# A change to a kernel

A Trainium2 kernel in raw Bass. Each change is traced through the code before it is run; then its result is given, and at the end why.

## The inputs

From the reference program:

~~~python
kernel_name = 'mk_seq_preln_d1_jaxref_r8_be46c2'
~~~

The reference program's inputs, by name, type and shape:

~~~text
L0_attn_x: float32 [16, 256, 128]
L0_attn_ln1_g: float32 [128]
L0_attn_ln1_b: float32 [128]
L0_attn_Wk: float32 [128, 128]
L0_attn_Wv: float32 [128, 128]
L0_attn_Wr: float32 [128, 128]
L0_attn_Wo: float32 [128, 128]
L0_attn_time_decay: float32 [128]
L0_attn_time_first: float32 [128]
L0_attn_mix_k: float32 [128]
L0_attn_mix_v: float32 [128]
L0_attn_mix_r: float32 [128]
L0_attn_ln2_g: float32 [128]
L0_attn_ln2_b: float32 [128]
L0_attn_Wfk: float32 [128, 512]
L0_attn_Wfv: float32 [512, 128]
L0_attn_Wfr: float32 [128, 128]
L0_ffn_w12: float32 [8, 512, 128]
L0_ffn_w3: float32 [8, 128, 256]
L0_ffn_gate_w: float32 [8, 128]
~~~

## The kernel

This version passes the check below.

~~~python
import concourse.bass as bass
from concourse import mybir
from concourse.alu_op_type import AluOpType as ALU
from contextlib import ExitStack
F32 = mybir.dt.float32
I32 = mybir.dt.int32
U32 = mybir.dt.uint32
ACT = mybir.ActivationFunctionType
B, L, D = 16, 256, 128
P = 128
TOKENS = B * L
TILES = TOKENS // P
TPC = 4
CT = TPC * P
BPC = CT // L
CHUNKS = TILES // TPC
FFN = 4 * D
FB = FFN // P
E, H = 8, 256
LN_EPS = 1e-5
WKV_EPS = 1e-8
VEC = {n: i for i, n in enumerate(
    ["ln1_g", "ln1_b", "mix_k", "mix_v", "mix_r", "ln2_g", "ln2_b", "time_decay", "time_first"])}
WOFF = {}
_at = 0
for _n, _w in [("Wk", D), ("Wv", D), ("Wr", D), ("Wo", D), ("Wfr", D), ("Wfk", FFN), ("Wfv", FFN), ("gate", E)]:
    WOFF[_n] = (_at, _at + _w)
    _at += _w
WCOLS = _at
TOPK = 2
ROW = D + 2
REGION = TOKENS + P
EW = 2 * H + 2 * D
SLOTS = TOKENS * TOPK // P + E
IDLE = E
RESULTS = TOKENS * TOPK
PAIRS = SLOTS // 2
BUFS = 6
NOWHERE = 2 * RESULTS
def build(nc, x_in, w_in, v_in, experts_in, out):
    ctx = ExitStack()
    with ctx:
        def sb(name, shape, dt=F32):
            return ctx.enter_context(nc.sbuf_tensor(name, shape, dt))
        def bank(name):
            return ctx.enter_context(nc.psum_tensor(name, [P, CT], F32))
        def sem(name):
            return ctx.enter_context(nc.semaphore(name))
        x_all = sb("x_all", [P, TILES, D])
        w_sb = sb("w_sb", [P, WCOLS])
        vec = sb("vec", [P, len(VEC)])
        ident = sb("ident", [P, P])
        decay = sb("decay", [P, CT])
        ew = sb("ew", [P, 2])
        neg_half = sb("neg_half", [P, 2, TILES])
        st1 = sb("st1", [P, TPC, 6]); mv1 = sb("mv1", [P, TPC, 2]); neg1 = sb("neg1", [P, TILES])
        st2 = sb("st2", [P, TPC, 6]); mv2 = sb("mv2", [P, TPC, 2]); neg2 = sb("neg2", [P, TPC])
        st3 = sb("st3", [P, TPC, 6]); mv3 = sb("mv3", [P, TPC, 2]); taken = sb("taken", [P, 3])
        var1 = sb("var1", [P, 2, TILES]); rs1 = sb("rs1", [P, 2, TILES])
        var2 = sb("var2", [P, TPC]); rs2 = sb("rs2", [P, TPC])
        var3 = sb("var3", [P, TPC]); rs3 = sb("rs3", [P, TPC])
        nm1 = sb("nm1", [P, 2, TILES]); nm2 = sb("nm2", [P, TPC]); held = sb("held", [P, 1]); held2 = sb("held2", [P, 1])
        z1 = sb("z1", [P, TPC, D]); y1 = sb("y1", [P, TPC, D])
        xn = sb("xn", [P, BPC, L + 1])
        rest_mix = sb("rest_mix", [P, 3]); w_mix = sb("w_mix", [P, 3, 2, D]); wfv_half = sb("wfv_half", [P, FFN])
        ek = sb("ek", [P, BPC, L]); ekv = sb("ekv", [P, CT])
        tr = sb("tr", [P, CT]); num = sb("num", [P, CT]); den = sb("den", [P, CT])
        rden = sb("rden", [P, CT]); gated = sb("gated", [P, CT]); rw = sb("rw", [P, CT])
        x2 = sb("x2", [P, TPC, D]); z2 = sb("z2", [P, TPC, D])
        yn = sb("yn", [P, BPC, L + 1]); ysum = sb("ysum", [P, BPC, L])
        trr = sb("trr", [P, CT]); hr = sb("hr", [P, FB, CT]); kk = sb("kk", [P, FB, CT])
        ffn = sb("ffn", [P, CT]); x3 = sb("x3", [P, TPC, D]); xm = sb("xm", [P, TPC, D]); xmT = sb("xmT", [P, CT])
        rows = sb("rows", [P, TPC, TOPK, ROW])
        pad = sb("pad", [P, ROW])
        tri = sb("tri", [P, P]); ones = sb("ones", [P, P])
        rev = sb("rev", [P, TPC, E]); region = sb("region", [P, TPC, E]); ids = sb("ids", [P, TILES, TOPK], I32)
        sc = sb("sc", [P, TPC, E]); eq = sb("eq", [P, TPC, E]); low = sb("low", [P, TPC])
        best = sb("best", [P, TOPK, TPC]); hot = sb("hot", [P, TOPK, TPC, E]); both = sb("both", [P, TPC, E])
        gap = sb("gap", [P, TPC]); egap = sb("egap", [P, TPC]); esum = sb("esum", [P, TPC]); prob = sb("prob", [P, TPC, TOPK])
        seen = sb("seen", [P, E]); chunk_seen = sb("chunk_seen", [P, E])
        spot = sb("spot", [P, TPC, E]); spots = sb("spots", [P, TOPK, TPC, E]); pos = sb("pos", [P, TOPK, TPC], U32)
        total = sb("total", [P, E]); total_i = sb("total_i", [P, E], I32)
        ntile_i = sb("ntile_i", [P, E], I32); ntile = sb("ntile", [P, E]); cum = sb("cum", [P, E])
        ones_e = sb("ones_e", [P, E]); slot_no = sb("slot_no", [P, SLOTS])
        past = sb("past", [P, SLOTS, E]); past_tiles = sb("past_tiles", [P, SLOTS, E])
        slot_e = sb("slot_e", [P, SLOTS]); slot_first = sb("slot_first", [P, SLOTS])
        slot_row = sb("slot_row", [P, SLOTS], I32); slot_w = sb("slot_w", [P, SLOTS], I32)
        pair_slot = sb("pair_slot", [P, BUFS, PAIRS // BUFS]); used = sb("used", [P, BUFS, PAIRS // BUFS])
        rounds_used = sb("rounds_used", [P, BUFS]); last_scatter = sb("last_scatter", [P, BUFS], I32)
        w_exp = sb("w_exp", [P, E * EW])
        xg = [sb(f"xg{n}", [P, 2, ROW]) for n in range(BUFS)]
        xgT = [sb(f"xgT{n}", [P, 2, P]) for n in range(2)]
        w_up = [sb(f"w_up{n}", [P, 2, 2 * H]) for n in range(2)]
        th = sb("th", [P, 2, H]); gate_h = sb("gate_h", [P, 2, H])
        hid = [sb(f"hid{n}", [P, 2, H // P, P]) for n in range(2)]
        yo = [sb(f"yo{n}", [P, 2, D]) for n in range(BUFS)]
        o_all = sb("o_all", [P, TILES, TOPK, D])
        rows_d = nc.dram_tensor("rows_d", [E * REGION + IDLE * P, ROW], F32, kind="Internal").ap()
        res_d = nc.dram_tensor("res_d", [RESULTS, D], F32, kind="Internal").ap()
        p_up = [ctx.enter_context(nc.psum_tensor(f"p_up{n}", [P, 2, CT], F32)) for n in range(2)]
        p_h = [p_up[0][:, 0, :], p_up[0][:, 1, :]]; p_k = p_up[1][:, 0, :]; p_v = p_up[1][:, 1, :]
        p_tr = bank("p_tr"); p_r = bank("p_r"); p_tok = bank("p_tok"); p_f = bank("p_f")
        names = """x_first x_second x_rest weights_in vecs_in zeroed ident_ready halves ew_ready ew2_ready decay_ready
        ln1_stats ln1_moments ln1_var ln1_rstd z1_ready nm1_ready nm2_ready y1_ready z1_T xn_ready
        kvr_done k_done v_done exp_done gate_r ekv_ready num_ready den_ready den_eps rden_ready gated_ready rw_ready
        wo_done x2_ready res_ready ln2_stats ln2_moments ln2_var ln2_rstd z2_ready z2_T yn_ready ysum_ready
        rr_done trr_ready fk_done relu_done kk_ready fv_done ffn_ready x3_ready mix_rest_ready w_mixed
        ln3_stats x3_kept ln3_moments ln3_var ln3_rstd xm_ready xm_T xmT_ready scores_done stored
        pads consts scores_in picking both_ready gap_ready egap_ready
        esum_ready prob1 prob2 chunk_seen_ready seen_ready rank_done spot_ready spots_ready pos_ready rows_copied ids_in
        dispatched idle_filled pad_filled total_done total_int table_steps table_w table_row table_used act_held act_held2 experts_in
        xg_T xgT_ready up_done tanh_ready gate_h_ready hid_ready down_done
        yo_ready""".split() + [f"o_in{c}" for c in range(CHUNKS)] + ["o_add1", "o_add2"]
        names += [f"{n}{b}" for n in ("xg_loaded", "scattered") for b in range(BUFS)]
        S = {n: sem(n) for n in names}
        def W(n):
            a, b = WOFF[n]
            return w_sb[:, a:b]
        def V(n):
            return vec[:, VEC[n]:VEC[n] + 1]
        def after(eng, name, count):
            if isinstance(count, int) and count <= 0:
                return
            eng.wait_ge(S[name], count)
        def upto(count):
            return min(count, CHUNKS) if isinstance(count, int) else count
        LN1_GROUPS = [(0, 1), (1, 2), (2, 5), (5, CHUNKS)]
        def after_ln1(eng, c):
            group = [n for n, (first, last) in enumerate(LN1_GROUPS) if not isinstance(c, int) or first <= c < last][-1]
            eng.wait_ge(S["nm1_ready"], group + 1)
        def tiles_of(c):
            return bass.ds(c * TPC, TPC)
        block = ctx.enter_context(nc.Block())
        def pipeline(eng, steps, count=CHUNKS, unroll=1, held=1):
            lags = [lag for _, lag in steps]
            first, last = min(lags), count - 1 + max(lags)
            lo, hi = max(lags) + held, count - 1 + min(lags)
            hi -= (hi + 1 - lo) % unroll
            def turn(i, known):
                for step, lag in steps:
                    if not isinstance(i, int) or 0 <= i - lag < count:
                        step(i - lag, (known - lag) % unroll)
            for i in range(first, lo):
                turn(i, i)
            with eng.Fori(lo, hi + 2 - unroll, unroll) as i:
                for u in range(unroll):
                    turn(i + u, lo + u)
            for i in range(hi + 1, last + 1):
                turn(i, i)
        def rounds(eng, steps, first_round):
            lags = [lag for _, lag in steps]
            last_round = (PAIRS - 1 + min(lags) - (BUFS - 1)) // BUFS
            def turn(r, u):
                for step, lag in steps:
                    if not isinstance(r, int) or 0 <= r * BUFS + u - lag < PAIRS:
                        off, place = divmod(u - lag, BUFS)
                        step(r * BUFS + (u - lag), r + off, place)
            for i in range(min(lags), first_round * BUFS):
                turn(i // BUFS, i % BUFS)
            with eng.Fori(first_round, last_round + 1) as r:
                for u in range(BUFS):
                    turn(r, u)
            for i in range((last_round + 1) * BUFS, PAIRS + max(lags)):
                turn(i // BUFS, i % BUFS)
        def fill_pads(eng, experts):
            for e in experts:
                n = eng.value_load(total_i[0:1, e:e + 1], min_val=0, max_val=TOKENS)
                eng.dma_start(rows_d[bass.ds(n + e * REGION, P), :], pad[:, :]).then_inc(S["pad_filled"], 16)
        @block.sync
        def _(sp):
            sp.dma_start(x_all[:, 0:TPC, :], x_in[:, 0:TPC, :]).then_inc(S["x_first"], 16)
            sp.dma_start(x_all[:, TPC:2 * TPC, :], x_in[:, TPC:2 * TPC, :]).then_inc(S["x_second"], 16)
            sp.dma_start(x_all[:, 2 * TPC:, :], x_in[:, 2 * TPC:, :]).then_inc(S["x_rest"], 16)
            def keep(c, _):
                after(sp, "x3_ready", c + 1)
                sp.dma_start(x_all[:, tiles_of(c), :], x3[:, :, :]).then_inc(S["x3_kept"], 16)
            pipeline(sp, [(keep, 0)])
            sp.wait_ge(S["total_int"], 1)
            sp.wait_ge(S["pads"], 3)
            fill_pads(sp, range(0, E, 2))
            sp.wait_ge(S["pad_filled"], 16 * E)
            sp.wait_ge(S["idle_filled"], 16)
            sp.wait_ge(S["dispatched"], 16 * TILES * TOPK)
            sp.wait_ge(S["table_row"], 1)
            def load(q, r, u):
                first_row = [nc.values_load(slot_row[0:1, bass.ds(q * 2 + n, 1)], engines=(mybir.EngineType.SP,),
                                            min_val=0, max_val=E * REGION + (IDLE - 1) * P) for n in range(2)]
                after(sp, f"scattered{u}", r * 32)
                for n in range(2):
                    sp.dma_start(xg[u][:, n, :], rows_d[bass.ds(first_row[n], P), :]).then_inc(S[f"xg_loaded{u}"], 16)
            rounds(sp, [(load, 0)], 1)
            sp.wait_ge(S["table_used"], 1)
            written = [nc.values_load(last_scatter[0:1, u:u + 1], engines=(mybir.EngineType.SP,), min_val=32,
                                      max_val=32 * PAIRS // BUFS) for u in range(BUFS)]
            for u in range(BUFS):
                sp.wait_ge(S[f"scattered{u}"], written[u])
            res_v = res_d.rearrange("(p t k) d -> p t k d", p=P, k=TOPK)
            for c in range(CHUNKS):
                sp.dma_start(o_all[:, c * TPC:(c + 1) * TPC, :, :], res_v[:, c * TPC:(c + 1) * TPC, :, :])\
                    .then_inc(S[f"o_in{c}"], 16)
        @block.gpsimd
        def _(pool):
            pool.memset(ident[:, :], 0.0).then_inc(S["zeroed"], 1)
            pool.memset(neg_half[:, :, :], -0.5).then_inc(S["halves"], 1)
            pool.memset(xn[:, :, 0:1], 0.0)
            pool.memset(yn[:, :, 0:1], 0.0)
            pool.memset(decay[:, :], 0.0).then_inc(S["zeroed"], 1)
            pool.wait_ge(S["zeroed"], 2)
            pool.affine_select(out=ident[:, :], in_=ident[:, :], compare_op=ALU.not_equal, fill=1.0, base=0,
                               pattern=[[-1, P]], channel_multiplier=1).then_inc(S["ident_ready"], 1)
            pool.memset(ones[:, :], 1.0).then_inc(S["consts"], 1)
            pool.memset(tri[:, :], 1.0).then_inc(S["consts"], 1)
            pool.memset(pad[:, :], 0.0).then_inc(S["pads"], 1)
            pool.wait_ge(S["pads"], 1)
            pool.memset(pad[:, D:D + 1].bitcast(I32), NOWHERE).then_inc(S["pads"], 1)
            pool.memset(ones_e[:, :], 1.0).then_inc(S["consts"], 1)
            pool.wait_ge(S["consts"], 2)
            pool.affine_select(out=tri[:, :], in_=tri[:, :], compare_op=ALU.is_gt, fill=0.0, base=0,
                               pattern=[[1, P]], channel_multiplier=-1).then_inc(S["consts"], 1)
            small = dict(channel_multiplier=0, allow_small_or_imprecise_dtypes=True)
            pool.iota(rev[:, :, :], pattern=[[0, TPC], [-1, E]], base=E, **small).then_inc(S["consts"], 1)
            pool.iota(region[:, :, :], pattern=[[0, TPC], [REGION, E]], base=0, **small).then_inc(S["consts"], 1)
            pool.iota(slot_no[:, :], pattern=[[1, SLOTS]], base=0, **small).then_inc(S["consts"], 1)
            pool.iota(pair_slot[:, :, :], pattern=[[2, BUFS], [2 * BUFS, PAIRS // BUFS]], base=0, **small).then_inc(S["consts"], 1)
            pool.iota(ids[:, :, :], pattern=[[TOPK, TILES], [1, TOPK]], base=0, channel_multiplier=TILES * TOPK)\
                .then_inc(S["consts"], 1)
            pool.wait_ge(S["pads"], 2)
            pool.memset(pad[:, D + 1:D + 2], 0.0).then_inc(S["pads"], 1)
            pool.wait_ge(S["halves"], 1)
            def ln1_power(n):
                first, last = LN1_GROUPS[n]
                part = slice(first * TPC, last * TPC)
                pool.wait_ge(S["ln1_var"], last)
                pool.tensor_tensor(rs1[:, :, part], var1[:, :, part], neg_half[:, :, part], ALU.pow).then_inc(S["ln1_rstd"], 1)
                pool.wait_ge(S["ln1_rstd"], n + 1)
                pool.tensor_tensor(nm1[:, :, part], rs1[:, :, part],
                                   neg1[:, part].rearrange("p (o t) -> p o t", o=1).to_broadcast([P, 2, (last - first) * TPC]),
                                   ALU.mult).then_inc(S["nm1_ready"], 1)
            for n in range(len(LN1_GROUPS) - 1):
                ln1_power(n)
            def last_ln1_power(c, _):
                if isinstance(c, int) and c == 0:
                    ln1_power(len(LN1_GROUPS) - 1)
            def ln2_power(c, _):
                after(pool, "ln2_var", c + 1)
                after(pool, "z2_ready", c)
                pool.tensor_tensor(rs2[:, :], var2[:, :], neg_half[:, 0, 0:TPC], ALU.pow).then_inc(S["ln2_rstd"], 1)
                after(pool, "ln2_rstd", c + 1)
                pool.tensor_tensor(nm2[:, :], rs2[:, :], neg2[:, :], ALU.mult).then_inc(S["nm2_ready"], 1)
            def add_residual(c, _):
                after(pool, "x2_ready", c + 1)
                pool.tensor_tensor(x_all[:, tiles_of(c), :], x_all[:, tiles_of(c), :], x2[:, :, :], ALU.add)\
                    .then_inc(S["res_ready"], 1)
            def add_ffn(c, _):
                after(pool, "ffn_ready", c + 1)
                after(pool, "res_ready", c + 1)
                after(pool, "x3_kept", 16 * c)
                after(pool, "xm_ready", c)
                pool.tensor_tensor(x3[:, :, :], ffn[:, :].rearrange("p (t d) -> p t d", t=TPC),
                                   x_all[:, tiles_of(c), :], ALU.add).then_inc(S["x3_ready"], 1)
            def shift_sum(c, _):
                after(pool, "yn_ready", c + 1)
                after(pool, "fk_done", FB * c)
                pool.tensor_tensor(ysum[:, :, :], yn[:, :, 1:L + 1], yn[:, :, 0:L], ALU.add)\
                    .then_inc(S["ysum_ready"], 1)
            def ln3_power(c, _):
                after(pool, "ln3_var", c + 1)
                after(pool, "xm_ready", c)
                pool.tensor_tensor(rs3[:, :], var3[:, :], neg_half[:, 0, 0:TPC], ALU.pow).then_inc(S["ln3_rstd"], 1)
            def dispatch(c, tiles):
                if 0 in tiles:
                    after(pool, "rows_copied", c + 1)
                    after(pool, "ids_in", c + 1)
                    after(pool, "prob2", c + 1)
                    after(pool, "pos_ready", c + 1)
                for t in tiles:
                    for k in range(TOPK):
                        pool.indirect_dma_start(
                            out=rows_d[:, :], out_offset=bass.IndirectOffsetOnAxis(ap=pos[:, k, t:t + 1], axis=0),
                            in_=rows[:, t, k, :], in_offset=None, bounds_check=c + E * REGION, oob_is_err=False)\
                            .then_inc(S["dispatched"], 16)
            pipeline(pool, [(ln2_power, 0), (lambda c, _: dispatch(c, [2, 3]), 3), (last_ln1_power, 2), (shift_sum, 0), (add_ffn, 1), (add_residual, 0), (ln3_power, 1), (lambda c, _: dispatch(c, [0, 1]), 2)])
            def scatter(q, r, u):
                after(pool, "yo_ready", q + 1)
                for n in range(2):
                    pool.indirect_dma_start(
                        out=res_d[:, :], out_offset=bass.IndirectOffsetOnAxis(ap=xg[u][:, n, D:D + 1].bitcast(U32), axis=0),
                        in_=yo[u][:, n, :], in_offset=None, bounds_check=q + RESULTS, oob_is_err=False)\
                        .then_inc(S[f"scattered{u}"], 16)
            rounds(pool, [(scatter, 0)], 0)
            for u in range(BUFS):
                pool.wait_ge(S[f"scattered{u}"], 32 * PAIRS // BUFS)
        @block.scalar
        def _(act):
            act.dma_start(vec[:, :], v_in).then_inc(S["vecs_in"], 16)
            act.dma_start(w_sb[:, :], w_in).then_inc(S["weights_in"], 16)
            act.dma_start(w_exp[:, :], experts_in).then_inc(S["experts_in"], 16)
            act.wait_ge(S["pads"], 3)
            act.dma_start(rows_d[E * REGION:, :].rearrange("(k p) w -> p k w", p=P),
                          pad[:, :].rearrange("p (o w) -> p o w", o=1).to_broadcast([P, IDLE, ROW])).then_inc(S["idle_filled"], 16)
            act.wait_ge(S["vecs_in"], 16)
            act.activation(ew[:, 0:1], V("time_decay"), ACT.Exp).then_inc(S["ew_ready"], 1)
            act.wait_ge(S["ew_ready"], 1)
            act.activation(ew[:, 1:2], ew[:, 0:1], ACT.Exp, scale=-1.0).then_inc(S["ew2_ready"], 1)
            act.wait_ge(S["zeroed"], 2)
            act.wait_ge(S["ew2_ready"], 1)
            dv = decay[:, :].rearrange("p (b l) -> p b l", b=BPC)
            act.activation(dv[:, :, 1:L], dv[:, :, 1:L], ACT.Identity, bias=ew[:, 1:2]).then_inc(S["decay_ready"], 1)
            mix = vec[:, VEC["mix_k"]:VEC["mix_k"] + 3]
            act.activation(rest_mix[:, :], mix, ACT.Copy, scale=-1.0, bias=1.0).then_inc(S["mix_rest_ready"], 1)
            act.wait_ge(S["mix_rest_ready"], 1)
            act.wait_ge(S["weights_in"], 16)
            for n, w in enumerate(["Wk", "Wv", "Wr"]):
                act.activation(w_mix[:, n, 0, :], W(w), ACT.Copy, scale=mix[:, n:n + 1])
                act.activation(w_mix[:, n, 1, :], W(w), ACT.Copy, scale=rest_mix[:, n:n + 1]).then_inc(S["w_mixed"], 1)
            act.activation(wfv_half[:, :], W("Wfv"), ACT.Copy, scale=0.5).then_inc(S["w_mixed"], 1)
            def normed_x(c, _):
                after(act, "z1_T", c + 1)
                after(act, "kvr_done", c)
                act.activation(xn[:, :, 1:L + 1], p_tr[:, :].rearrange("p (b l) -> p b l", b=BPC), ACT.Identity,
                               bias=V("ln1_b"), scale=V("ln1_g")).then_inc(S["xn_ready"], 1)
            def first_apply(c, _):
                after_ln1(act, c)
                after(act, "z1_T", c)
                after(act, "act_held", c)
                act.activation(held[:, :], V("mix_k"), ACT.Copy).then_inc(S["act_held"], 1)
                for t in range(TPC):
                    xt = x_all[:, bass.ds(c * TPC + t, 1), :].rearrange("p o d -> p (o d)")
                    last = act.activation(z1[:, t, :], xt, ACT.Identity, scale=rs1[:, 1, bass.ds(c * TPC + t, 1)],
                                          bias=nm1[:, 1, bass.ds(c * TPC + t, 1)])
                last.then_inc(S["z1_ready"], 1)
            def first_norm(c, _):
                after_ln1(act, c)
                after(act, "x2_ready", c)
                after(act, "act_held2", c)
                act.activation(held2[:, :], V("mix_k"), ACT.Copy).then_inc(S["act_held2"], 1)
                for t in range(TPC):
                    xt = x_all[:, bass.ds(c * TPC + t, 1), :].rearrange("p o d -> p (o d)")
                    last = act.activation(y1[:, t, :], xt, ACT.Identity, scale=rs1[:, 0, bass.ds(c * TPC + t, 1)],
                                          bias=nm1[:, 0, bass.ds(c * TPC + t, 1)])
                last.then_inc(S["y1_ready"], 1)
            def second_apply(c, _):
                after(act, "nm2_ready", c + 1)
                after(act, "z2_T", c)
                for t in range(TPC):
                    last = act.activation(z2[:, t, :], x2[:, t, :], ACT.Identity, scale=rs2[:, t:t + 1], bias=nm2[:, t:t + 1])
                last.then_inc(S["z2_ready"], 1)
            def exps(c, _):
                after(act, "k_done", c + 1)
                after(act, "den_ready", c)
                pk = p_k[:, :].rearrange("p (b l) -> p b l", b=BPC)
                act.activation(ek[:, :, 0:1], pk[:, :, 0:1], ACT.Exp, bias=V("time_first"))
                act.activation(ek[:, :, 1:L], pk[:, :, 1:L], ACT.Exp).then_inc(S["exp_done"], 1)
            def tanh_r(c, _):
                after(act, "kvr_done", c + 1)
                after(act, "gated_ready", c)
                act.activation(tr[:, :], p_r[:, :], ACT.Tanh, scale=0.5).then_inc(S["gate_r"], 1)
            def normed_y(c, _):
                after(act, "z2_T", c + 1)
                after(act, "ysum_ready", c)
                after(act, "rr_done", c)
                act.activation(yn[:, :, 1:L + 1], p_tr[:, :].rearrange("p (b l) -> p b l", b=BPC), ACT.Identity,
                               bias=V("ln2_b"), scale=V("ln2_g")).then_inc(S["yn_ready"], 1)
            def gate_y(c, _):
                after(act, "rr_done", c + 1)
                after(act, "ffn_ready", c)
                act.activation(trr[:, :], p_tok[:, :], ACT.Tanh, scale=0.5).then_inc(S["trr_ready"], 1)
            def relu(f):
                def step(c, _):
                    after(act, "fv_done", FB * (c - 1) + f + 1)
                    after(act, "fk_done", FB * c + f + 1)
                    act.activation(hr[:, f, :], p_h[f % 2][:, :], ACT.Relu, scale=0.5).then_inc(S["relu_done"], 1)
                return step
            def square(f):
                def step(c, _):
                    after(act, "relu_done", FB * c + f + 1)
                    act.activation(kk[:, f, :], hr[:, f, :], ACT.Square).then_inc(S["kk_ready"], 1)
                return step
            def normed_m(c, _):
                after(act, "xm_T", c + 1)
                after(act, "scores_done", c)
                act.activation(xmT[:, :], p_tr[:, :], ACT.Copy).then_inc(S["xmT_ready"], 1)
            def copy_rows(c, _):
                after(act, "xm_ready", c + 1)
                after(act, "dispatched", 16 * TPC * TOPK * c)
                act.activation(rows[:, :, :, 0:D], xm[:, :, :].rearrange("p t (o d) -> p t o d", o=1).to_broadcast([P, TPC, TOPK, D]),
                               ACT.Copy).then_inc(S["rows_copied"], 1)
            def gap_exp(c, _):
                after(act, "gap_ready", c + 1)
                after(act, "prob2", c)
                act.activation(egap[:, :], gap[:, :], ACT.Exp).then_inc(S["egap_ready"], 1)
            pipeline(act, [(relu(1), 3), (square(1), 3), (exps, 1), (first_apply, 0), (relu(2), 3), (square(2), 3), (tanh_r, 1), (normed_m, 4), (second_apply, 2),
                           (relu(3), 3), (square(3), 3), (normed_y, 2), (first_norm, 1), (normed_x, 0), (gate_y, 2), (relu(0), 2), (square(0), 2), (gap_exp, 4), (copy_rows, 4)])
            act.wait_ge(S["total_int"], 1)
            fill_pads(act, range(1, E, 2))
            loaded = [act.alloc_register(f"first_col{n}") for n in range(2)]
            act.wait_ge(S["table_w"], 1)
            act.wait_ge(S["experts_in"], 16)
            def tanh(q, _, u):
                after(act, "up_done", q + 1)
                after(act, "gate_h_ready", q)
                act.activation(th[:, :, :], p_up[u % 2][:, :, 0:H], ACT.Tanh, scale=0.5).then_inc(S["tanh_ready"], 1)
            def turned_rows(q, _, u):
                after(act, "xg_T", q + 1)
                after(act, "up_done", q - 1)
                act.activation(xgT[u % 2][:, :, :], p_tr[:, 0:2 * P].rearrange("p (n m) -> p n m", n=2), ACT.Copy)\
                    .then_inc(S["xgT_ready"], 1)
            def expert_weights(q, _, u):
                act.load(loaded, slot_w[0:1, bass.ds(q * 2, 2)])
                for n in range(2):
                    first_col = act.snap(loaded[n], min_val=0, max_val=(E - 1) * EW)
                    act.activation(w_up[u % 2][:, n, :], w_exp[:, bass.ds(first_col, 2 * H)], ACT.Copy)
            rounds(act, [(turned_rows, -1), (tanh, 0), (expert_weights, -2)], 1)
            for c in range(CHUNKS):
                act.wait_ge(S["o_add2"], c + 1)
                act.dma_start(out[:, c * TPC:(c + 1) * TPC, :], x_all[:, c * TPC:(c + 1) * TPC, :]).then_inc(S["stored"], 16)
            act.wait_ge(S["stored"], 16 * CHUNKS)
        @block.tensor
        def _(pe):
            pe.wait_ge(S["ident_ready"], 1)
            pe.wait_ge(S["weights_in"], 16)
            pe.wait_ge(S["consts"], 9)
            def warm_up(products):
                for _ in range(products):
                    pe.matmul(p_f[:, :], ident[:, :], W("Wfk"), start=True, stop=True)
            warm_up(1)
            pe.wait_ge(S["w_mixed"], 4)
            def turn_tiles(src, done):
                for t in range(TPC):
                    mm = pe.transpose(p_tr[:, t * P:(t + 1) * P], src[:, t, :], ident[:, :])
                mm.then_inc(S[done], 1)
            def turn_x(c, _):
                after(pe, "z1_ready", c + 1)
                after(pe, "yn_ready", c - 1)
                if isinstance(c, int):
                    after(pe, "xn_ready", c)
                turn_tiles(z1, "z1_T")
            def project(n, p_out, done, guards):
                def step(c, _):
                    after(pe, "xn_ready", c + 1)
                    for name, count in guards(c):
                        after(pe, name, count)
                    o = p_out[:, :].rearrange("p (b l) -> p b l", b=BPC)
                    pe.matmul(o, w_mix[:, n, 0, :], xn[:, :, 1:L + 1], start=True, stop=False)
                    pe.matmul(o, w_mix[:, n, 1, :], xn[:, :, 0:L], start=False, stop=True).then_inc(S[done], 1)
                return step
            k_in = project(0, p_k, "k_done", lambda c: [("exp_done", c)])
            v_in = project(1, p_v, "v_done", lambda c: [("ekv_ready", c)])
            r_in = project(2, p_r, "kvr_done", lambda c: [("gate_r", c)] + [("spot_ready", c - 3)])
            def attn_out(c, _):
                after(pe, "rw_ready", c + 1)
                after(pe, "trr_ready", c)
                for t in range(TPC):
                    mm = pe.matmul(p_tok[:, t * P:(t + 1) * P], rw[:, t * P:(t + 1) * P], W("Wo"),
                                   start=True, stop=True)
                mm.then_inc(S["wo_done"], 1)
            def turn_y(c, _):
                after(pe, "z2_ready", c + 1)
                after(pe, "xmT_ready", c - 1)
                if isinstance(c, int):
                    after(pe, "xn_ready", upto(c + 2))
                turn_tiles(z2, "z2_T")
            def gate_in(c, _):
                after(pe, "yn_ready", c + 1)
                after(pe, "x2_ready", c + 1)
                for t in range(TPC):
                    tile = yn[:, t // 2, 1 + (t % 2) * P:1 + (t % 2 + 1) * P]
                    mm = pe.matmul(p_tok[:, t * P:(t + 1) * P], tile, W("Wfr"), start=True, stop=True)
                mm.then_inc(S["rr_done"], 1)
            def ffn_in(f):
                def step(c, _):
                    after(pe, "ysum_ready", c + 1)
                    after(pe, "relu_done", FB * c + f - 1)
                    pe.matmul(p_h[f % 2][:, :], W("Wfk")[:, f * P:(f + 1) * P],
                              ysum[:, :, :].rearrange("p b l -> p (b l)"), start=True, stop=True)\
                        .then_inc(S["fk_done"], 1)
                return step
            def ffn_out(f):
                def step(c, _):
                    after(pe, "kk_ready", FB * c + f + 1)
                    if f == 0:
                        after(pe, "ffn_ready", c)
                    for t in range(TPC):
                        mm = pe.matmul(p_f[:, t * P:(t + 1) * P], kk[:, f, t * P:(t + 1) * P],
                                       wfv_half[:, f * P:(f + 1) * P],
                                       start=(f == 0 and t == 0), stop=(f == FB - 1 and t == TPC - 1))
                    mm.then_inc(S["fv_done"], 1)
                return step
            def turn_m(c, _):
                after(pe, "xm_ready", c + 1)
                after(pe, "xn_ready", upto(c + 4))
                if isinstance(c, int):
                    after(pe, "yn_ready", upto(c + 2))
                    after(pe, "xmT_ready", c)
                turn_tiles(xm, "xm_T")
            def scores(c, _):
                after(pe, "xmT_ready", c + 1)
                after(pe, "gate_r", upto(c + 4))
                if isinstance(c, int):
                    after(pe, "spot_ready", c)
                for t in range(TPC):
                    mm = pe.matmul(p_r[:, t * E:(t + 1) * E], xmT[:, t * P:(t + 1) * P], W("gate"), start=True, stop=True)
                mm.then_inc(S["scores_done"], 1)
            def ranks(c, _):
                after(pe, "both_ready", c + 1)
                after(pe, "scores_in", c + 1)
                r = p_r[:, 0:TPC * E].rearrange("p (t e) -> p t e", t=TPC)
                after(pe, "seen_ready", c + 1)
                pe.matmul(r, tri[:, :], both[:, :, :], start=True, stop=False)
                for t in range(TPC - 1):
                    pe.matmul(r[:, t + 1:, :], ones[:, :], both[:, t:t + 1, :].to_broadcast([P, TPC - 1 - t, E]),
                              start=False, stop=False)
                pe.matmul(r, ones[:, :], seen[:, :].rearrange("p (o e) -> p o e", o=1).to_broadcast([P, TPC, E]),
                          start=False, stop=True).then_inc(S["rank_done"], 1)
            pipeline(pe, [(turn_y, 2), (ffn_out(2), 3), (ffn_out(3), 3), (turn_x, 0), (gate_in, 2), (ranks, 4), (ffn_in(0), 2), (k_in, 0), (attn_out, 1), (ffn_in(1), 2), (v_in, 0),
                          (ffn_in(2), 2), (r_in, 0), (turn_m, 3), (ffn_out(0), 2), (ffn_in(3), 2), (scores, 3), (ffn_out(1), 2)])
            pe.wait_ge(S["seen_ready"], CHUNKS + 1)
            pe.wait_ge(S["spot_ready"], CHUNKS)
            pe.matmul(p_r[:, 0:E], ones[:, :], seen[:, :], start=True, stop=True).then_inc(S["total_done"], 1)
            pe.wait_ge(S["table_w"], 1)
            pe.wait_ge(S["dispatched"], 16 * TILES * TOPK)
            warm_up(2)
            pe.wait_ge(S["experts_in"], 16)
            loaded = [pe.alloc_register(f"first_col{n}") for n in range(2)]
            def turn_rows(q, r, u):
                after(pe, f"xg_loaded{u}", r * 32 + 32)
                after(pe, "xgT_ready", q)
                for n in range(2):
                    mm = pe.transpose(p_tr[:, n * P:(n + 1) * P], xg[u][:, n, 0:D], ident[:, :])
                mm.then_inc(S["xg_T"], 1)
            def up(q, _, u):
                after(pe, "xgT_ready", q + 1)
                for n in range(2):
                    for h in range(2 * H // P):
                        mm = pe.matmul(p_up[u % 2][:, n, h * P:(h + 1) * P], w_up[u % 2][:, n, h * P:(h + 1) * P],
                                       xgT[u % 2][:, n, :], start=True, stop=True)
                mm.then_inc(S["up_done"], 1)
            def down(q, _, u):
                pe.load(loaded, slot_w[0:1, bass.ds(q * 2, 2)])
                first_col = [pe.snap(value, min_val=0, max_val=(E - 1) * EW) for value in loaded]
                after(pe, "hid_ready", q + 1)
                after(pe, "yo_ready", q - 1)
                for n in range(2):
                    for j in range(2):
                        mm = pe.matmul((p_r, p_f)[u % 2][:, n * D:(n + 1) * D], hid[u % 2][:, n, j, :],
                                       w_exp[:, bass.ds(first_col[n] + (2 * H + j * D), D)],
                                       start=(j == 0), stop=(j == 1))
                mm.then_inc(S["down_done"], 1)
            rounds(pe, [(turn_rows, -1), (up, 0), (down, 1)], 1)
        @block.vector
        def _(dve):
            dve.memset(seen[:, :], 0.0).then_inc(S["seen_ready"], 1)
            def moments(src, st, mv, which, c):
                for t in range(TPC):
                    last = dve.bn_stats(st[:, t, :], src(t))
                last.then_inc(S[which + "_stats"], 1)
                after(dve, which + "_stats", c + 1)
                w = int(which[2]) - 1
                dve.tensor_copy(taken[:, w:w + 1], st[:, TPC - 1, 0:1])
                for t in range(TPC):
                    last = dve.bn_aggr(mv[:, t, :], st[:, t, :])
                last.then_inc(S[which + "_moments"], 1)
                after(dve, which + "_moments", c + 1)
            def ln1(c, _):
                if isinstance(c, int) and c < 2:
                    dve.wait_ge(S["x_first" if c == 0 else "x_second"], 16)
                else:
                    dve.wait_ge(S["x_rest"], 16)
                moments(lambda t: x_all[:, bass.ds(c * TPC + t, 1), :].rearrange("p o d -> p (o d)"), st1, mv1, "ln1", c)
                dve.tensor_scalar(neg1[:, tiles_of(c)], mv1[:, :, 0], -1.0, None, ALU.mult)
                dve.tensor_scalar(var1[:, 0, tiles_of(c)], mv1[:, :, 1], LN_EPS, None, ALU.add)
                dve.tensor_scalar(var1[:, 1, tiles_of(c)], mv1[:, :, 1], 1.0 + LN_EPS, LN_EPS * LN_EPS, ALU.mult, ALU.add)\
                    .then_inc(S["ln1_var"], 1)
            def ln1_group(n):
                first, last = LN1_GROUPS[n]
                if last - first == 1:
                    ln1(first, 0)
                else:
                    with dve.Fori(first, last) as c:
                        ln1(c, 0)
            for n in range(len(LN1_GROUPS) - 1):
                ln1_group(n)
            def last_ln1(c, _):
                if isinstance(c, int) and c == 0:
                    ln1_group(len(LN1_GROUPS) - 1)
            dve.wait_ge(S["decay_ready"], 1)
            dve.wait_ge(S["consts"], 9)
            def wkv_sums(c, _):
                after(dve, "exp_done", c + 1)
                after(dve, "v_done", c + 1)
                ekf = ek[:, :, :].rearrange("p b l -> p (b l)")
                dve.tensor_tensor(ekv[:, :], ekf, p_v[:, :], ALU.mult).then_inc(S["ekv_ready"], 1)
                dve.tensor_tensor_scan(den[:, :], decay[:, :], ekf, 0.0, ALU.mult, ALU.add).then_inc(S["den_ready"], 1)
                after(dve, "den_ready", c + 1)
                dve.tensor_scalar(den[:, :], den[:, :], WKV_EPS, None, ALU.add).then_inc(S["den_eps"], 1)
                after(dve, "ekv_ready", c + 1)
                dve.tensor_tensor_scan(num[:, :], decay[:, :], ekv[:, :], 0.0, ALU.mult, ALU.add)\
                    .then_inc(S["num_ready"], 1)
            def invert(c, _):
                after(dve, "den_eps", c + 1)
                dve.reciprocal(rden[:, :], den[:, :]).then_inc(S["rden_ready"], 1)
            def receptance(c, _):
                after(dve, "gate_r", c + 1)
                after(dve, "num_ready", c + 1)
                dve.scalar_tensor_tensor(out=gated[:, :], in0=tr[:, :], scalar=1.0, in1=num[:, :],
                                         op0=ALU.add, op1=ALU.mult).then_inc(S["gated_ready"], 1)
                after(dve, "gated_ready", c + 1)
                after(dve, "rden_ready", c + 1)
                after(dve, "wo_done", c)
                dve.tensor_tensor(rw[:, :], gated[:, :], rden[:, :], ALU.mult).then_inc(S["rw_ready"], 1)
            def ln2(c, _):
                after(dve, "wo_done", c + 1)
                after(dve, "y1_ready", c + 1)
                after(dve, "res_ready", c)
                dve.scalar_tensor_tensor(out=x2[:, :, :], in0=p_tok[:, :].rearrange("p (t d) -> p t d", t=TPC),
                                         scalar=0.5, in1=y1[:, :, :], op0=ALU.mult, op1=ALU.add)\
                    .then_inc(S["x2_ready"], 1)
                after(dve, "x2_ready", c + 1)
                moments(lambda t: x2[:, t, :], st2, mv2, "ln2", c)
                after(dve, "nm2_ready", c)
                dve.tensor_scalar(neg2[:, :], mv2[:, :, 0], -1.0, None, ALU.mult)
                dve.tensor_scalar(var2[:, :], mv2[:, :, 1], LN_EPS, None, ALU.add).then_inc(S["ln2_var"], 1)
            def gated_ffn(c, _):
                after(dve, "fv_done", FB * (c + 1))
                after(dve, "trr_ready", c + 1)
                after(dve, "x3_ready", c)
                dve.scalar_tensor_tensor(out=ffn[:, :], in0=trr[:, :], scalar=1.0, in1=p_f[:, :],
                                         op0=ALU.add, op1=ALU.mult).then_inc(S["ffn_ready"], 1)
            def ln3(c, _):
                after(dve, "x3_ready", c + 1)
                moments(lambda t: x3[:, t, :], st3, mv3, "ln3", c)
                after(dve, "ln3_rstd", c)
                dve.tensor_scalar(var3[:, :], mv3[:, :, 1], LN_EPS, None, ALU.add).then_inc(S["ln3_var"], 1)
            def ln3_apply(c, _):
                after(dve, "ln3_rstd", c + 1)
                after(dve, "xm_T", c)
                after(dve, "rows_copied", c)
                for t in range(TPC):
                    last = dve.tensor_scalar(xm[:, t, :], x3[:, t, :], mv3[:, t, 0:1], rs3[:, t:t + 1],
                                             ALU.subtract, ALU.mult)
                last.then_inc(S["xm_ready"], 1)
            def flat(ap, o):
                return ap.rearrange("p (t o) -> p t o", o=1).to_broadcast([P, TPC, E])
            PICKS = 10
            def picked(c, ins, n):
                ins.then_inc(S["picking"], 1)
                after(dve, "picking", c * PICKS + n)
            def pick_one(c, k, n, sc):
                picked(c, dve.tensor_reduce(best[:, k, :], sc, mybir.AxisListType.X, ALU.max), n + 1)
                picked(c, dve.tensor_tensor(eq[:, :, :], sc, flat(best[:, k, :], E), ALU.is_equal), n + 2)
                picked(c, dve.tensor_tensor(eq[:, :, :], eq[:, :, :], rev[:, :, :], ALU.mult), n + 3)
                picked(c, dve.tensor_reduce(low[:, :], eq[:, :, :], mybir.AxisListType.X, ALU.max), n + 4)
                picked(c, dve.tensor_tensor(hot[:, k, :, :], rev[:, :, :], flat(low[:, :], E), ALU.is_equal), n + 5)
            def pick(c, _):
                after(dve, "scores_done", c + 1)
                scores = p_r[:, 0:TPC * E].rearrange("p (t e) -> p t e", t=TPC)
                pick_one(c, 0, 0, scores)
                dve.scalar_tensor_tensor(out=sc[:, :, :], in0=hot[:, 0, :, :], scalar=-3.0e38, in1=scores,
                                         op0=ALU.mult, op1=ALU.add).then_inc(S["scores_in"], 1)
                after(dve, "scores_in", c + 1)
                pick_one(c, 1, 5, sc[:, :, :])
                after(dve, "rank_done", c)
                dve.tensor_tensor(both[:, :, :], hot[:, 0, :, :], hot[:, 1, :, :], ALU.add).then_inc(S["both_ready"], 1)
                dve.tensor_tensor(gap[:, :], best[:, 1, :], best[:, 0, :], ALU.subtract).then_inc(S["gap_ready"], 1)
            def place(c, _):
                after(dve, "rank_done", c + 1)
                dve.tensor_tensor(spot[:, :, :], region[:, :, :], p_r[:, 0:TPC * E].rearrange("p (t e) -> p t e", t=TPC),
                                  ALU.add).then_inc(S["spot_ready"], 1)
                dve.tensor_reduce(chunk_seen[:, :], both[:, :, :].rearrange("p t e -> p e t"), mybir.AxisListType.X,
                                  ALU.add).then_inc(S["chunk_seen_ready"], 1)
                after(dve, "spot_ready", c + 1)
                for k in range(TOPK):
                    last = dve.tensor_tensor(spots[:, k, :, :], hot[:, k, :, :], spot[:, :, :], ALU.mult)
                last.then_inc(S["spots_ready"], 1)
                after(dve, "chunk_seen_ready", c + 1)
                dve.tensor_tensor(seen[:, :], seen[:, :], chunk_seen[:, :], ALU.add).then_inc(S["seen_ready"], 1)
                after(dve, "spots_ready", c + 1)
                after(dve, "dispatched", 16 * TPC * TOPK * c)
                with nc.allow_low_precision(reason="whole numbers under 2**24, summed in float32"):
                    dve.tensor_reduce(pos[:, :, :], spots[:, :, :, :], mybir.AxisListType.X, ALU.add)\
                        .then_inc(S["pos_ready"], 1)
            def label(c, _):
                after(dve, "egap_ready", c + 1)
                dve.tensor_scalar(esum[:, :], egap[:, :], 1.0, None, ALU.add).then_inc(S["esum_ready"], 1)
                after(dve, "dispatched", 16 * TPC * TOPK * c)
                dve.tensor_copy(rows[:, :, :, D:D + 1].bitcast(I32),
                                ids[:, tiles_of(c), :].rearrange("p t (k o) -> p t k o", o=1)).then_inc(S["ids_in"], 1)
                after(dve, "esum_ready", c + 1)
                dve.reciprocal(prob[:, :, 0], esum[:, :]).then_inc(S["prob1"], 1)
                after(dve, "prob1", c + 1)
                dve.tensor_copy(rows[:, :, 0, D + 1], prob[:, :, 0])
                dve.tensor_tensor(rows[:, :, 1, D + 1], prob[:, :, 0], egap[:, :], ALU.mult).then_inc(S["prob2"], 1)
            pipeline(dve, [(ln2, 2), (wkv_sums, 1), (invert, 1), (pick, 4), (gated_ffn, 3), (receptance, 1), (ln3, 3), (place, 4), (last_ln1, 2), (label, 4), (ln3_apply, 3)])
            steps_made = [0]
            def link(ins):
                steps_made[0] += 1
                ins.then_inc(S["table_steps"], 1)
                dve.wait_ge(S["table_steps"], steps_made[0])
            dve.wait_ge(S["total_done"], 1)
            link(dve.tensor_copy(total[:, :], p_r[:, 0:E]))
            dve.tensor_copy(total_i[:, :], total[:, :]).then_inc(S["total_int"], 1)
            link(dve.tensor_scalar(ntile_i[:, :], total[:, :], float(P - 1), None, ALU.add))
            link(dve.tensor_scalar(ntile_i[:, :], ntile_i[:, :], P.bit_length() - 1, None, ALU.arith_shift_right))
            link(dve.tensor_copy(ntile[:, :], ntile_i[:, :]))
            link(dve.tensor_tensor_scan(cum[:, :], ones_e[:, :], ntile[:, :], 0.0, ALU.mult, ALU.add))
            over_e = lambda ap: ap.rearrange("p (s o) -> p s o", o=1).to_broadcast([P, SLOTS, E])
            over_s = lambda ap: ap.rearrange("p (o e) -> p o e", o=1).to_broadcast([P, SLOTS, E])
            link(dve.tensor_tensor(past[:, :, :], over_e(slot_no[:, :]), over_s(cum[:, :]), ALU.is_ge))
            link(dve.tensor_reduce(slot_e[:, :], past[:, :, :], mybir.AxisListType.X, ALU.add))
            dve.tensor_scalar(slot_w[:, :], slot_e[:, :], float(E - 1), float(EW), ALU.min, ALU.mult).then_inc(S["table_w"], 1)
            link(dve.tensor_tensor(past_tiles[:, :, :], past[:, :, :], over_s(ntile[:, :]), ALU.mult))
            link(dve.tensor_reduce(slot_first[:, :], past_tiles[:, :, :], mybir.AxisListType.X, ALU.add))
            link(dve.tensor_tensor(slot_first[:, :], slot_no[:, :], slot_first[:, :], ALU.subtract))
            link(dve.tensor_scalar(slot_first[:, :], slot_first[:, :], float(P), None, ALU.mult))
            dve.scalar_tensor_tensor(out=slot_row[:, :], in0=slot_e[:, :], scalar=float(REGION), in1=slot_first[:, :],
                                     op0=ALU.mult, op1=ALU.add).then_inc(S["table_row"], 1)
            link(dve.tensor_scalar(used[:, :, :], pair_slot[:, :, :], cum[:, E - 1:E], None, ALU.is_lt))
            link(dve.tensor_reduce(rounds_used[:, :], used[:, :, :], mybir.AxisListType.X, ALU.add))
            dve.tensor_scalar(last_scatter[:, :], rounds_used[:, :], 1.0, 32.0, ALU.max, ALU.mult).then_inc(S["table_used"], 1)
            def gate_hidden(q, _, u):
                after(dve, "tanh_ready", q + 1)
                after(dve, "hid_ready", q)
                dve.scalar_tensor_tensor(out=gate_h[:, :, :], in0=th[:, :, :], scalar=1.0, in1=p_up[u % 2][:, :, 0:H],
                                         op0=ALU.add, op1=ALU.mult).then_inc(S["gate_h_ready"], 1)
                after(dve, "gate_h_ready", q + 1)
                after(dve, "down_done", q - 1)
                dve.tensor_tensor(hid[u % 2][:, :, :, :].rearrange("p n j m -> p n (j m)"), gate_h[:, :, :],
                                  p_up[u % 2][:, :, H:2 * H], ALU.mult).then_inc(S["hid_ready"], 1)
            def weigh(q, r, u):
                after(dve, "down_done", q + 1)
                after(dve, f"scattered{u}", r * 32)
                for n in range(2):
                    last = dve.tensor_scalar(yo[u][:, n, :], (p_r, p_f)[u % 2][:, n * D:(n + 1) * D], xg[u][:, n, D + 1:D + 2], 0.5,
                                             ALU.mult, ALU.mult)
                last.then_inc(S["yo_ready"], 1)
            rounds(dve, [(gate_hidden, 0), (weigh, 1)], 2)
            for c in range(CHUNKS):
                dve.wait_ge(S[f"o_in{c}"], 16)
                dve.wait_ge(S["x3_kept"], 16 * CHUNKS)
                part = slice(c * TPC, (c + 1) * TPC)
                dve.tensor_tensor(x_all[:, part, :], x_all[:, part, :], o_all[:, part, 0, :], ALU.add).then_inc(S["o_add1"], 1)
                dve.wait_ge(S["o_add1"], c + 1)
                dve.tensor_tensor(x_all[:, part, :], x_all[:, part, :], o_all[:, part, 1, :], ALU.add).then_inc(S["o_add2"], 1)
def kernel(**inputs):
    import numpy as np
    import concourse.bacc as bacc
    from concourse.bass_utils import run_bass_kernel_spmd as run
    a = {k.replace("L0_attn_", "").replace("L0_ffn_", ""): np.asarray(v) for k, v in inputs.items()}
    arrays = {
        "x": a["x"].reshape(TILES, P, D).transpose(1, 0, 2),
        "weights": np.concatenate([a["Wk"], a["Wv"], a["Wr"], a["Wo"], a["Wfr"], a["Wfk"],
                                   a["Wfv"].reshape(FB, P, D).transpose(1, 0, 2).reshape(P, FFN),
                                   a["gate_w"].T], axis=1),
        "vecs": np.stack([a[n] for n in VEC], axis=1),
        "experts": np.concatenate([a["w12"].transpose(2, 0, 1),
                                   a["w3"].transpose(2, 0, 1).reshape(2, P, E, D).transpose(1, 2, 0, 3).reshape(P, E, 2 * D)],
                                  axis=2).reshape(P, E * EW),
    }
    arrays = {k: np.ascontiguousarray(v) for k, v in arrays.items()}
    nc = bacc.Bacc("TRN2", target_bir_lowering=False, num_devices=1)
    args = [nc.dram_tensor(k, v.shape, F32, kind="ExternalInput").ap() for k, v in arrays.items()]
    args.append(nc.dram_tensor("out", [P, TILES, D], F32, kind="ExternalOutput").ap())
    build(nc, *args)
    r = run(nc, [arrays], core_ids=[0])
    return r.results[0]["out"].transpose(1, 0, 2).reshape(B, L, D)
~~~

## The check

Each version is built for the chip and then run in the instruction-level simulator with its race detector on. The run must end, and the outputs must be finite and agree with the reference within bounds. A version can fail by a data race, a semaphore race, a deadlock, NaN or inf, wrong values, a read of memory that it has not written, or a refusal by the build. The simulator fills memory that was never written with NaN and refuses most reads of bytes that still belong to an earlier tile.

## Change 1, to the kernel above

~~~diff
--- before.py
+++ after.py
@@ -35,7 +35,7 @@
 IDLE = E
 RESULTS = TOKENS * TOPK
 PAIRS = SLOTS // 2
-BUFS = 6
+BUFS = 9
 NOWHERE = 2 * RESULTS
 def build(nc, x_in, w_in, v_in, experts_in, out):
     ctx = ExitStack()
~~~

### Trace

1. The diff has one hunk: `BUFS` goes from 6 to 9. It alters the lists `xg` and `yo`, the semaphores `xg_loaded{b}` and `scattered{b}`, the shapes of `pair_slot`, `used`, `rounds_used`, `last_scatter`, the bound `32 * PAIRS // BUFS`, and the unrolling and `place` argument in `rounds`. That argument selects `xgT[u % 2]`, `w_up[u % 2]`, `hid[u % 2]`, `p_up[u % 2]` and `(p_r, p_f)[u % 2]`.

2. Sizes. SLOTS = 4096*2/128 + 8 = 72 and PAIRS = 36, so PAIRS // BUFS = 4 exactly. `pair_slot` holds 9 x 4 values 2u + 18r, which is twice the pair number q = 9r + u. `last_scatter` lies between 32 and 128, and the pool's closing wait is 128 = 4 rounds of 32. The counts agree.

3. Space. `xg` grows by 3*260*4 = 3120 bytes and `yo` by 3*256*4 = 3072 bytes. The SBUF total before is close to 192,000 bytes plus small padding, so about 200,000 after it. The Trainium skill (SBUF page) gives about 208 KiB usable, or 212,992 bytes. It fits. Semaphores go from 124 to 130.

4. Loop bounds in `rounds`. SP: last_round = (35-8)//9 = 3, loop 1..3. Scalar with minimum lag -2: 25//9 = 2, loop 1..2, tail from 27. Tensor with minimum lag -1: 26//9 = 2, tail from 27. Vector: loop 2..3, tail turn 36 for `weigh(35)`. Pool: loop 0..3. Each pair is visited once, and `divmod(u - lag, BUFS)` gives place = q mod 9 everywhere, so the engines agree on which buffer a pair uses.

5. Ring of nine. `load` waits `scattered{u}` at r*32 before refilling `xg[u]`. For q = 9 that is 32, reached by both scatters of q = 0. `weigh` uses the same wait for `yo[u]`. These nine-deep buffers are closed by the per-buffer waits.

6. Do the two-deep buffers still alternate? With six, place parity equals q parity. With nine: q = 7 has place 7, index 1; q = 8 has place 8, index 0; q = 9 has place 0, index 0; q = 10 has place 1, index 1. Pairs 8 and 9 share an index, and again 17/18 do not: 17 has place 8 (index 0) and 18 has place 0 (index 0), so they share as well. The same holds for 26/27.

7. `w_up` at that seam. Scalar turn 7 issues `turned_rows(8)`, then `tanh(7)`, then `expert_weights(9)`. `turned_rows(8)` increments `xgT_ready` to 9. `tanh(7)` waits `up_done` >= 8, meaning `up(7)` is finished. `expert_weights(9)` then writes `w_up[0]` with no wait of its own.
The tensor engine's `up(8)` waits only `after(pe, "xgT_ready", q + 1)` = 9 and reads `w_up[0]`. Nothing printed makes `expert_weights(9)` follow `up(8)`: `up_done` = 9 is awaited first by `tanh(8)`, in the next turn. The write and the reads are unordered over the same bytes.

8. `xgT` at the seam. `turned_rows(9)` waits `after(act, "up_done", q - 1)` = 8, which covers `up(7)`, yet it writes `xgT[0]`, which `up(8)` reads. Does `xg_T` >= 10 help? On the tensor queue `turn_rows(9)` is issued in turn 8 before `up(8)`, so its increment does not cover `up(8)`. This is a second unordered pair.

9. PSUM at the seam. `up(9)` waits `xgT_ready` >= 10, from `turned_rows(9)`, which the scalar engine issues before `tanh(8)`. So `up(9)` may write `p_up[0]` while `tanh(8)` and `gate_hidden(8)` read it. The PSUM page counts such same-bank access as a collision.

10. Later stages: `down(9)` waits `yo_ready` >= 8, so `weigh(8)` may still read `p_r`; and `gate_hidden(9)` waits `down_done` >= 8 while `down(8)` reads `hid[0]`. Both have the same gap.

11. Could a hang come before? The waits need only earlier-pair increments, and their numbers do not depend on BUFS parity, so no cycle appears. The build has no new operand form.

12. The seam is reached unconditionally at q = 8/9, and the first exposed pair is `expert_weights(9)` against `up(8)` on `w_up[0]`. Corrupted values could follow, but the missing order exists on every schedule and the race detector is expected to report it first. The forecast is a data race.

Verdict before the run: it fails with a data race (chance of passing: 2 in 100).

### Result

The version failed with a data race.

~~~text
RaceCondition: Single-core race (core 0)
WRITE(w_up0) without proper synchronization with prior op READ(w_up0) which is PE instruction #557, but this WRITE is only synchronized with PE instructions through #550.
Prior Instruction I-3554 :  PE Matmult wait:S[xgT_ready]>=9 out=[dt.float32@p_up0_set:[[1024, 128], [1, 128]]] in=[dt.float32@xgT0_set:[[256, 128], [1, 128]], dt.float32@w_up0_set:[[1024, 128], [1, 128]]] start_tensor_calc=True stop_tensor_calc=True tile_size=(128, 128) tile_position=(0, 0) 
Current Instruction I-2134 : ACT Activation out=[dt.float32@w_up0_set:[[1024, 128], [1, 512]]] in=[dt.float32@w_exp_set:R[Activation_tmp_2132][[6144, 128], [1, 512]], 0, 1, 0] func=ActivationFunctionType.Copy 
~~~

## Trying a fix

Step 7 found this: I-2134, `expert_weights` writing `w_up0`, is ordered through PE #550, not #557, an `up` that waited `xgT_ready` >= 9. A repair by waits must order each seam pair after its predecessor; steps 8 to 10 name the other places. Place 0 marks the seam, so waits suffice.

~~~diff
--- before.py
+++ after.py
@@ -403,8 +403,10 @@
             def turned_rows(q, _, u):
                 after(act, "xg_T", q + 1)
-                after(act, "up_done", q - 1)
+                after(act, "up_done", q - min(u, 1))
                 act.activation(xgT[u % 2][:, :, :], p_tr[:, 0:2 * P].rearrange("p (n m) -> p n m", n=2), ACT.Copy)\
                     .then_inc(S["xgT_ready"], 1)
             def expert_weights(q, _, u):
+                if u == 0:
+                    after(act, "up_done", q)
                 act.load(loaded, slot_w[0:1, bass.ds(q * 2, 2)])
                 for n in range(2):
@@ -530,4 +532,6 @@
                 mm.then_inc(S["xg_T"], 1)
             def up(q, _, u):
+                if u == 0:
+                    after(pe, "hid_ready", q)
                 after(pe, "xgT_ready", q + 1)
                 for n in range(2):
@@ -540,5 +544,5 @@
                 first_col = [pe.snap(value, min_val=0, max_val=(E - 1) * EW) for value in loaded]
                 after(pe, "hid_ready", q + 1)
-                after(pe, "yo_ready", q - 1)
+                after(pe, "yo_ready", q - min(u, 1))
                 for n in range(2):
                     for j in range(2):
@@ -724,5 +728,5 @@
                                          op0=ALU.add, op1=ALU.mult).then_inc(S["gate_h_ready"], 1)
                 after(dve, "gate_h_ready", q + 1)
-                after(dve, "down_done", q - 1)
+                after(dve, "down_done", q - min(u, 1))
                 dve.tensor_tensor(hid[u % 2][:, :, :, :].rearrange("p n j m -> p n (j m)"), gate_h[:, :, :],
                                   p_up[u % 2][:, :, H:2 * H], ALU.mult).then_inc(S["hid_ready"], 1)
~~~

At place 0 each write to a two-deep buffer now waits for the last reader of the pair before, on all five buffer kinds. Elsewhere the sharing pairs are two or three apart, which the old waits cover. The new risk is a deadlock: at 8/9, `up(8)`, `gate_hidden(8)`, `down(8)` and `weigh(8)` each run without needing the step that waits for them. No space, register or semaphore is added, so a pass is likely. Chance of passing: 90 in 100.

The patched version passed the check.

The run confirms that the added waits order the seam in the simulator; the patched version was not run on a chip. The patch cures the fault and keeps nine buffers. No run tested the hunks apart. The wait added in `turned_rows` is redundant: `expert_weights(9)`, earlier on the same queue, already waits `up_done` >= 9. At each wrap the patch gives up the overlap of `expert_weights(q)` with `up(q - 1)`, for q = 9, 18 and 27.

## Why change 1 failed

A buffer of two with waits that look two pairs back is safe only while neighbouring pairs take different indices. The rule comes from the code: an even `BUFS` kept place parity equal to pair parity. The Trainium skill's architecture page says engines synchronize only through semaphores and calls unsynced access to the same memory a real hazard, so a chip is exposed too (not run).

The trace in hindsight. The forecast of a data race was right, and step 7 decided it. Step 6 contains a false phrase, "17/18 do not"; as the same sentence ends by saying, they do share. Step 11 says that the waits need only earlier-pair increments; many need the same pair's, as `up(q)` needs `xgT_ready` >= q + 1 from `turned_rows(q)`, though no cycle follows from that. The failing run settles the doubt on `w_up` only. The gaps of steps 8 to 10, on `xgT`, `p_up`, `p_r` and `hid`, follow from the code but were not reported. The patched version orders all of them, and its pass does not show which of them the race detector would have named.

To carry over. When the depth of a ring changes and smaller rings are indexed by `u % 2` of its place, check that the depth is a multiple of two or that the waits at the wrap cover the pair before, as they do in the patch. Trace the pairs on both sides of the wrap against waits that look two pairs back.
